# A change to a kernel

A Trainium2 kernel in Tile for eight cores. Each change is traced through the code before it is run; then its result is given, and at the end why.

## The inputs

From the reference program:

~~~python
kernel_name = 'mk_adj_preln_d2_adj_r2_608ef7'
_drawn_inputs = setup_float32
def setup_float32(seed: int=0):
    np.random.seed(seed)
    _w = jnp.asarray
    def _rec_inputs():
        import jax
        import jax.numpy as jnp
        _gk = jax.random.key(0)
        x = -0.0002928 + 1 * jax.random.normal(jax.random.fold_in(_gk, 1), (4096, 256), jnp.float32)
        _a = jax.random.bernoulli(jax.random.fold_in(_gk, 2), 0.000976562, (4096, 4096))
        _a = jnp.logical_or(_a, jnp.swapaxes(_a, -1, -2))
        _a = jnp.logical_or(_a, jnp.eye(4096, dtype=bool))
        _af = _a.astype(jnp.float32)
        adj = _af
        return (x, adj)
    x, adj = _rec_inputs()
    def _L0_gnn_setup():
        import jax, jax.numpy as jnp
        import numpy as np
        N = 4096
        D = 256
        L = 2
        NEG_SLOPE = 0.01
        def _gat_layer(x, W, adj):
            proj = x @ W
            Wh, Ws = jnp.split(proj, 2, axis=-1)
            scores = Wh @ Ws.T
            a = jax.nn.softmax(scores, axis=-1) * adj
            out = a @ Wh
            out = out + x
            return jax.nn.leaky_relu(out, NEG_SLOPE)
        key = jax.random.key(0)
        k1, k2, k3 = jax.random.split(key, 3)
        inputs = jax.random.normal(k1, (N, D), dtype=jnp.float32)
        adj = jax.random.randint(k2, (N, N), 0, 2).astype(jnp.float32)
        W_stack = jax.random.normal(k3, (L, D, 2 * D), dtype=jnp.float32) * (1.0 / np.sqrt(D))
        return {'inputs': inputs, 'adj': adj, 'W_stack': W_stack}
    _L0_gnn_all = _L0_gnn_setup()
    _L0_gnn_in = {k: v for k, v in _L0_gnn_all.items() if k in ('W_stack',)}
    del _L0_gnn_all
    def _L1_gnn_setup():
        import jax, jax.numpy as jnp
        import numpy as np
        N = 4096
        IN_C = 256
        OUT_C = 256
        key = jax.random.key(0)
        k1, k2, k3 = jax.random.split(key, 3)
        adj_matrix = jax.random.uniform(k1, (N, N), dtype=jnp.float32)
        x = jax.random.uniform(k2, (N, IN_C), dtype=jnp.float32)
        weight = jax.random.uniform(k3, (IN_C, OUT_C), dtype=jnp.float32) / 4 - 0.125
        return {'x': x, 'adj_matrix': adj_matrix, 'weight': weight}
    _L1_gnn_all = _L1_gnn_setup()
    _L1_gnn_in = {k: v for k, v in _L1_gnn_all.items() if k in ('weight',)}
    del _L1_gnn_all
    return {'x': x, 'adj': adj, 'L0_gnn_W_stack': _L0_gnn_in['W_stack'], 'L1_gnn_weight': _L1_gnn_in['weight']}
def setup_float32(seed=0):
    import zlib
    import numpy as np
    out = dict(_drawn_inputs(seed))
    spreads = {}
    factors = {'L0_gnn_W_stack': 3.848}
    for name, (base, spread) in spreads.items():
        noise = np.random.default_rng([zlib.crc32(name.encode()), seed]).standard_normal(out[name].shape)
        drawn = base * np.exp(spread * noise) if base else spread * noise
        out[name] = jnp.asarray(drawn.astype(out[name].dtype))
    for name, factor in factors.items():
        out[name] = (out[name] * factor).astype(out[name].dtype)
    return out
def setup_inputs():
    return {k: jnp.asarray(v).astype(jnp.bfloat16) for k, v in setup_float32(0).items()}
~~~

## The kernel

This version passes the check below.

~~~python
from contextlib import ExitStack
import concourse.bass as bass
import concourse.tile as tile
from concourse import mybir
from concourse.libnrt import PhysicalAddress, get_dma_mask_from_physical, logical_to_physical_core_id
BF = mybir.dt.bfloat16
HF = mybir.dt.float16
F32 = mybir.dt.float32
U32 = mybir.dt.uint32
AF = mybir.ActivationFunctionType
ALU = mybir.AluOpType
AX = mybir.AxisListType
ET = mybir.EngineType
N, D, R, T = 4096, 256, 8, 4
P = 128
EPS = 1e-5
SLOPE = 0.01
def input_shard_spec():
    rows = (("core_a", "core_b", "hbm"), None)
    return {"x": rows, "adj": rows}
def kernel(tc, ins, outs):
    nc = tc.nc
    out = outs[0]
    with ExitStack() as es_:
        pool = lambda name, bufs: es_.enter_context(tc.sbuf_pool(name=name, bufs=bufs))
        pspool = lambda name, bufs: es_.enter_context(tc.psum_pool(name=name, bufs=bufs))
        const, keep, work, ework = pool("const", 1), pool("keep", 1), pool("work", 2), pool("ework", 3)
        adjp, small, snd_p, hTp = pool("adjp", 4), pool("small", 3), pool("snd_p", 4), pool("hTp", 4)
        ep = pool("ep", 4)
        ps_s, ps_t, ps_o = pspool("ps_s", 4), pspool("ps_t", 2), pspool("ps_o", 2)
        kh = [[keep.tile([P, R, D], HF, name=f"kh{l}_{c}") for c in range(T)] for l in range(2)]
        ks = [[keep.tile([P, R, D], HF, name=f"ks{l}_{c}") for c in range(T)] for l in range(2)]
        gg = [keep.tile([P, R, D], HF, name=f"gg{c}") for c in range(T)]
        og = [kh[0][c][:].bitcast(BF) for c in range(T)]
        cc = es_.enter_context(tc.collective(
            replica_groups=[list(range(R))], shared_outs=[a[:] for a in (*kh[0], *kh[1], *ks[0], *ks[1], *gg)], sems=24,
        ))
        es_.enter_context(tc.manual_schedule(engines={ET.PE, ET.DVE, ET.Activation, ET.Pool, ET.SP}))
        nc.scalar.preload_act_table_set("natural_log_exp_and_others")
        x0 = keep.tile([P, T, D], BF, name="x0")
        xv = ins["x"].rearrange("(q p e) d -> p q e d", p=P, e=2)
        nc.sync.dma_start(out=x0[:, 0, :], in_=xv[:, 0, 0, :])
        wst = [const.tile([P, 2, 512], BF, name=f"wst{l}") for l in range(2)]
        wv = ins["L0_gnn_W_stack"].rearrange("l (k p) e -> l p k e", p=P)
        nc.sync.dma_start(out=wst[0][:], in_=wv[0])
        nc.sync.dma_start(out=x0[:, 1, :], in_=xv[:, 0, 1, :])
        nc.sync.dma_start(out=x0[:, 2:T, :], in_=xv[:, 1, :, :])
        adj = [None] * T
        def rows_of(t):
            return ins["adj"].rearrange("(q p e) n -> q e p n", p=P, e=2)[t // 2, t % 2]
        def load_adj(t, q=None, h=None):
            q = q or nc.gpsimd
            if h != 1:
                adj[t] = adjp.tile([P, N], BF, name="adj")
            src = rows_of(t)
            if h is None:
                q.dma_start(out=adj[t][:], in_=src)
                return
            cut = lambda a: a.rearrange("p (r h f) -> p r h f", r=R, h=2)[:, :, h, :]
            q.dma_start(out=cut(adj[t][:]), in_=cut(src))
        load_adj(0, nc.sync)
        zw = nc.const_aps.tensor(1.0, [P, 512], BF)
        ident = const.tile([P, P], BF, name="ident")
        nc.gpsimd.memset(ident[:], 0.0)
        nc.gpsimd.affine_select(
            out=ident[:], in_=ident[:], compare_op=ALU.not_equal, fill=1.0, base=0,
            pattern=[[-1, P]], channel_multiplier=1,
        )
        identh = const.tile([P, P], HF, name="identh")
        nc.vector.tensor_copy(identh[:], ident[:])
        identf = const.tile([P, P], F32, name="identf")
        nc.vector.tensor_copy(identf[:], ident[:])
        eps_t = const.tile([P, 1], F32, name="eps_t")
        nc.vector.memset(eps_t[:], EPS)
        warm = ps_o.tile([P, 512], F32, name="o")
        def keep_warm(k, w=512):
            for _ in range(k):
                nc.tensor.matmul(warm[:, 0:w], zw[:, 0:P], zw[:, 0:w], start=True, stop=True)
        keep_warm(7)
        at = [[keep.tile([P, R // 2, P, 2], BF, name=f"at{t}_{c}")[:] for c in range(T)] for t in range(T)]
        plain = (0,)
        pair = [gg[2 + q][:].bitcast(BF) for q in range(2)]
        resid = [[keep.tile([P, D], HF, name=f"res{t}") for t in range(T)]] * 2
        xr = [keep.tile([P, D], F32, name=f"xr{t}") for t in range(T)]
        qt = [[keep.tile([P, 2, P], HF, name=f"qt{t}") for t in range(T)]] * 2
        yown = [keep.tile([P, D], HF, name=f"yown{t}") for t in range(T)]
        fo = [y[:].bitcast(BF) for y in yown]
        dinv = keep.tile([P, T], F32, name="dinv")
        ldinv = keep.tile([P, T], F32, name="ldinv")
        deg = keep.tile([P, T], F32, name="deg")
        rdinv = keep.tile([P, T], F32, name="rdinv")
        def bcast(dst, src, sem):
            dst = dst if isinstance(dst, bass.AP) else dst[:]
            src = src if isinstance(src, bass.AP) else src[:]
            inc = cc.remote_dma_broadcast_einops(dst, src, remote_sem=cc.sems[sem], repeat="R p f -> S p R f")
            cc.wait_inc(cc.sems[sem], inc, acquire=[dst])
        def proj_a(l, t, early=0):
            tp = {0: ps_t, 1: ps_s, 2: ps_o}[early].tile([P, 2, P], HF, name=("tp", "s", "o")[early])
            for k in range(2):
                nc.tensor.transpose(tp[:, k, :], resid[l][t][:, k * P:(k + 1) * P], identh[:])
            hT = hTp.tile([P, 2, P], HF, name="hT")
            if l:
                nc.scalar.activation(out=hT[:], in_=tp[:], func=AF.Copy)
            else:
                nc.vector.tensor_copy(hT[:], tp[:])
            return hT
        def send_wh(l, t, snd):
            bcast(kh[l][t], snd[:, 0:D], 16 + l * T + t)
        def proj_b(l, t, hT, early=False):
            if early:
                pw, pj = (ps_s.tile([P, D], F32, name="s")[:] for _ in range(2))
            else:
                both = (ps_t if l else ps_o).tile([P, 512], F32, name="tp" if l else "o")
                pw, pj = both[:, D:], both[:, 0:D]
            snd = snd_p.tile([P, 512], HF, name="snd")
            for m in range(2):
                for k in range(2):
                    nc.tensor.matmul(
                        pw[:, m * P:(m + 1) * P], wst[l][:, k, D + m * P:D + (m + 1) * P], hT[:, k, :],
                        start=k == 0, stop=k == 1,
                    )
            if early:
                nc.scalar.activation(out=snd[:, D:], in_=pw, func=AF.Copy)
                bcast(ks[l][t], snd[:, D:], l * T + t)
            for k in range(2):
                nc.tensor.matmul(pj, hT[:, k, :], wst[l][:, k, 0:D], start=k == 0, stop=k == 1)
            if not early:
                nc.scalar.activation(out=snd[:, D:], in_=pw, func=AF.Copy)
                bcast(ks[l][t], snd[:, D:], l * T + t)
            nc.scalar.activation(out=snd[:, 0:D], in_=pj, func=AF.Copy)
            if not early:
                send_wh(l, t, snd)
            return snd
        def proj_c(l, t, snd):
            tq = ps_o.tile([P, 2, P], HF, name="o")
            for k in range(2):
                nc.tensor.transpose(tq[:, k, :], snd[:, k * P:(k + 1) * P], identh[:])
            nc.vector.tensor_copy(qt[l][t][:], tq[:])
        def by_rank(a, t):
            flat = a.rearrange("p k i h -> p (k i h)")
            return flat.rearrange("p (k h i) -> p k h i", h=2, i=P) if t in plain else a.rearrange("p k i h -> p k h i")
        def adj_tr(t, c, dve=False):
            tp = ps_t.tile([P, R, P], BF, name="tp")
            for r in range(R):
                o = r * 512 + c // 2 * 256 + c % 2
                nc.tensor.transpose(tp[:, r, :], adj[t][:, o:o + 2 * P - 1:2], ident[:])
            if dve:
                nc.vector.tensor_copy(by_rank(at[t][c], t), tp[:].rearrange("p (k h) i -> p k h i", h=2))
            else:
                nc.scalar.activation(
                    out=by_rank(at[t][c], t), in_=tp[:].rearrange("p (k h) i -> p k h i", h=2), func=AF.Copy
                )
        mv = small.tile([P, T, 2], F32, name="mv0")
        lv = small.tile([P, T], F32, name="lv0")
        sc = small.tile([P, T], F32, name="sc0")
        cent = [work.tile([P, D], F32, name="f32p" if t % 2 else "f32w") for t in range(T)]
        def ln_bn(t):
            bst = small.tile([P, 6], F32, name="ln_st")
            nc.vector.bn_stats(out=bst[:], in_=x0[:, t, :])
            nc.vector.bn_aggr(out=mv[:, t, :], in_=bst[:])
        def ln_rstd(a, b):
            nc.scalar.activation(out=lv[:, a:b], in_=mv[:, a:b, 1], func=AF.Ln, bias=eps_t[:])
            nc.scalar.activation(out=sc[:, a:b], in_=lv[:, a:b], func=AF.Exp, scale=-0.5)
        def ln_cent(t):
            nc.vector.tensor_scalar(
                out=cent[t][:], in0=x0[:, t, :], scalar1=mv[:, t, 0:1], scalar2=0.0, op0=ALU.subtract, op1=ALU.max
            )
        def ln_mul(t):
            nc.vector.tensor_scalar(out=resid[0][t][:], in0=cent[t][:], scalar1=sc[:, t:t + 1], scalar2=None, op0=ALU.mult)
        snds = []
        ln_bn(0)
        ln_rstd(0, 1)
        ln_cent(0)
        ln_mul(0)
        keep_warm(2, P)
        ln_bn(1)
        ln_rstd(1, 2)
        hT = proj_a(0, 0, True)
        keep_warm(4, P)
        snds.append(proj_b(0, 0, hT, True))
        ln_cent(1)
        ln_bn(2)
        ln_mul(1)
        keep_warm(2, P)
        ln_rstd(2, 3)
        hT = proj_a(0, 1, True)
        ln_cent(2)
        ln_bn(3)
        ln_mul(2)
        keep_warm(2, P)
        snds.append(proj_b(0, 1, hT, True))
        ln_rstd(3, 4)
        send_wh(0, 0, snds[0])
        load_adj(1, h=0)
        send_wh(0, 1, snds[1])
        proj_c(0, 0, snds[0])
        da = [keep.tile([P, D], F32, name=f"da{t}") for t in range(T - 1)]
        djunk = const.tile([P, 16, 64], BF, name="djunk")
        degq = keep.tile([P, 2, 4], F32, name="degq")
        dspread = keep.tile([P, 2, 4, 32], HF, name="dspread")
        ones = const.tile([P, 1], HF, name="ones")
        nc.gpsimd.memset(ones[:], 1.0)
        fold = const.tile([P, 32], F32, name="fold")
        nc.vector.reduce_sum(fold[:], ident[:].rearrange("p (b j) -> p j b", j=32), axis=AX.X)
        def degree_pool(t, b):
            a = da[t]
            nc.gpsimd.tensor_tensor(
                out=a[:], in0=adj[t][:, 0:D] if b == 1 else a[:], in1=adj[t][:, b * D:(b + 1) * D], op=ALU.add
            )
        def load_blocks(t):
            adj[t] = adjp.tile([P, N], BF, name="adj")
            blk = adj[t][:].rearrange("p (k a j) -> p k a j", a=4, j=64)
            src = rows_of(t).rearrange("(a i) (k b j) -> a b i k j", a=4, b=4, j=64)
            nc.gpsimd.memset(blk[0:32, 0, 0, 0:2], 0.0)
            for b in range(4):
                for a in range(4):
                    nc.sync.dma_start(out=blk[b * 32:(b + 1) * 32, :, a, :], in_=src[a, b])
        def block_tr(t, q, h):
            rs = slice(h * 4, h * 4 + 4)
            blk = adj[t][:].bitcast(U32).rearrange("p (r q f) -> p q r f", r=R, q=2)
            nc.vector.transpose(pair[q][:, rs].bitcast(U32), blk[:, q, rs, :])
            if h:
                view = pair[q].rearrange("p r (i e) -> p r i e", e=2)
                for e in range(2):
                    nc.gpsimd.tensor_copy(
                        at[t][2 * q + e],
                        view[:, :, :, e].rearrange("p (k h) i -> p k i h", h=2),
                    )
        def degree_q(t, a):
            src = adj[t][:].rearrange("p (k a j) -> p k a j", a=4, j=64)[:, :, a, :]
            nc.scalar.activation(out=djunk[:], in_=src, func=AF.Copy, accum_out=degq[:, t - 2, a:a + 1])
        def degree_sum(t):
            nc.scalar.activation(
                out=djunk[:, 0:4, :], in_=da[t][:].rearrange("p (a j) -> p a j", j=64), func=AF.Copy,
                accum_out=deg[:, t:t + 1],
            )
        def dinv_of(src, a, b):
            d1 = small.tile([P, T], F32, name="d1")
            nc.scalar.activation(out=d1[:, a:b], in_=src, func=AF.Ln, bias=1.0)
            nc.scalar.activation(out=dinv[:, a:b], in_=d1[:, a:b], func=AF.Exp, scale=-0.5)
            nc.scalar.activation(out=ldinv[:, a:b], in_=d1[:, a:b], func=AF.Copy, scale=-0.5)
            nc.scalar.activation(out=rdinv[:, a:b], in_=d1[:, a:b], func=AF.Exp, scale=0.5)
        def degree_spread():
            nc.vector.reduce_sum(degq[:, 0, :], da[2][:].rearrange("p (a j) -> p a j", a=4), axis=AX.X)
            for k in range(2):
                nc.vector.tensor_tensor(
                    out=dspread[:, k], in0=fold[:].unsqueeze(1).to_broadcast([P, 4, 32]),
                    in1=degq[:, k, :].unsqueeze(2).to_broadcast([P, 4, 32]), op=ALU.mult,
                )
        def degree_fin():
            pd = ps_o.tile([P, 2], F32, name="o")
            for k in range(2):
                nc.tensor.matmul(
                    pd[:, k:k + 1], dspread[:, k].rearrange("p a j -> p (a j)"), ones[:], start=True, stop=True
                )
            nc.vector.tensor_copy(deg[:, 2:T], pd[:])
            dinv_of(deg[:, 2:T], 2, T)
        order = ((0, 0), (0, 1), (1, 0), (1, 1), (0, 2), (1, 2), (0, 3), (2, 0), (1, 3), (2, 1), (2, 2), (2, 3))
        order2 = ((0, 0), (1, 0), (0, 1), (1, 1), (0, 2), (2, 0), (0, 3), (1, 2), (2, 1), (1, 3), (2, 2), (2, 3))
        items = [(l, *a) for l in range(2) for a in (*(order, order2)[l], *((3, c) for c in range(T)))]
        where = {it: [j for j in items if j[:2] == it[:2]].index(it) for it in items}
        viadma = (19, 21)
        starts = [[m for m in range(2, 8 * T) if m - (4 if m in viadma else 2) == n] for n in range(8 * T)]
        area = dict(i=0)
        ahead = (18,)
        scratch = {items[n]: nc.dram_tensor(f"scr{n}", (4, P, D), HF) for n in viadma}
        late = ((1, T - 1),)
        direct = ((0, T - 1), (1, T - 1))
        st = {}
        def s_stage(l, t, c, mid=None, pre=None):
            s = [ps_s.tile([P, 512], F32, name="s") for _ in range(2)]
            if (l, t) not in st:
                st[l, t] = dict(nm=keep.tile([P, T], F32, name=f"nm{l}{t}"), ls=keep.tile([P, 2 * T], F32, name=f"ls{l}{t}"), obs=[])
            d = st[l, t]
            i = where[l, t, c]
            nm = d["nm"]
            hm = small.tile([P, 2], F32, name="hm")
            for h in range(2):
                for k in range(2):
                    nc.tensor.matmul(
                        s[h][:], qt[l][t][:, k, :],
                        ks[l][c][:, h::2, k * P:(k + 1) * P], start=k == 0, stop=k == 1,
                    )
                nc.vector.reduce_max(hm[:, h:h + 1], s[h][:], axis=AX.X, negate=True)
                if mid and h == 0:
                    mid()
            nc.vector.tensor_tensor(out=nm[:, i:i + 1], in0=hm[:, 0:1], in1=hm[:, 1:2], op=ALU.min)
            if pre:
                pre()
            e = ep.tile([P, R // 2, P, 2], HF, name="e")
            moved = (l, t, c) in scratch
            ev = e[:].rearrange("p k i h -> p (k i h)")
            for h in range(2):
                eo, ei = by_rank(e[:], t)[:, :, h], s[h][:].rearrange("p (k i) -> p k i", i=P)
                if moved:
                    eo = ev.rearrange("p (b k j h) -> p k b j h", b=4, k=4, h=2)[:, :, :, :, h]
                    ei = s[h][:].rearrange("p (k b j) -> p k b j", b=4, k=4)
                nc.scalar.activation(
                    out=eo, in_=ei, func=AF.Exp, bias=nm[:, i:i + 1], accum_out=d["ls"][:, h * T + i:h * T + i + 1]
                )
            if moved:
                scr = scratch[l, t, c]
                nc.sync.dma_start(out=scr.ap().rearrange("b p x -> p b x"), in_=ev.rearrange("p (b x) -> p b x", b=4))
                if "t" not in area:
                    area["t"] = adjp.tile([P, N], BF, name="adj")[:].bitcast(HF).rearrange("p (s x) -> p s x", s=4)
                blk = area["t"][:, area["i"] % 3]
                area["i"] += 1
                nc.sync.dma_start(out=blk, in_=scr.ap().rearrange("b (i a) x -> (b i) (a x)", a=4))
                return blk
            return e
        def t_tr(e, t):
            tp = ps_t.tile([P, R // 2, P, 2], HF, name="tp")
            if t in plain:
                for r in sorted(range(R), key=lambda r: r % 2):
                    nc.tensor.transpose(by_rank(tp[:], t)[:, r // 2, r % 2], by_rank(e[:], t)[:, r // 2, r % 2], identh[:])
                return tp
            for k in range(R // 2):
                nc.tensor.transpose(
                    tp[:, k].rearrange("p i h -> p (i h)").bitcast(F32),
                    e[:, k].rearrange("p i h -> p (i h)").bitcast(F32), identf[:],
                )
            return tp
        def t_blocks(n):
            tr = area["t"][:, 3]
            nc.vector.transpose(
                tr.bitcast(U32).rearrange("p (k i a) -> p k a i", k=4, a=4),
                es.pop(n).bitcast(U32).rearrange("p (a k j) -> p k a j", a=4, k=4),
            )
            pts[n] = t_mul(*items[n], tr.rearrange("p (k i h) -> p k i h", k=4, h=2))
        def t_mul(l, t, c, tp):
            pt = ework.tile([P, R // 2, P, 2], HF, name="pt")
            nc.vector.tensor_tensor(out=pt[:], in0=tp if isinstance(tp, bass.AP) else tp[:], in1=at[t][c], op=ALU.mult)
            return pt
        def o_stage(l, t, c, pt):
            o = ps_o.tile([P, D], F32, name="o")
            for r in range(R):
                nc.tensor.matmul(o[:], by_rank(pt[:], t)[:, r // 2, r % 2], kh[l][c][:, r, :], start=r == 0, stop=r == R - 1)
            obs = st[l, t]["obs"]
            if len(obs) < T - 1 or (l, t) not in direct:
                ob = work.tile([P, D], F32, name=f"ob{len(obs)}")
                i = len(obs)
                scaled = "wl" in st[l, t] and (l, t) not in late
                st[l, t].setdefault("scaled", set()).update([i] * scaled)
                nc.scalar.activation(
                    out=ob[:], in_=o[:], func=AF.Copy, scale=st[l, t]["wl"][:, i:i + 1] if scaled else 1.0
                )
                obs.append(ob)
                return None
            return o
        def weights_a(l, t):
            d = st[l, t]
            d["nmin"] = small.tile([P, 1], F32, name="nmin")
            nc.vector.tensor_reduce(out=d["nmin"][:], in_=d["nm"][:], axis=AX.X, op=ALU.min)
            d["w"] = small.tile([P, 2, T], F32, name="w")
            for h in range(2):
                nc.scalar.activation(out=d["w"][:, h, :], in_=d["nm"][:], func=AF.Exp, scale=-1.0, bias=d["nmin"][:])
        def weights_b(l, t):
            d = st[l, t]
            junk = small.tile([P, 2 * T], F32, name="junk")
            lt = small.tile([P, 1], F32, name="lt")
            nc.vector.scalar_tensor_tensor(
                out=junk[:], in0=d["w"][:].rearrange("p h c -> p (h c)"), scalar=1.0, in1=d["ls"][:],
                op0=ALU.mult, op1=ALU.mult, accum_out=lt[:],
            )
            rl = small.tile([P, 1], F32, name="rl")
            nc.vector.reciprocal(rl[:], lt[:])
            wl = small.tile([P, T], F32, name="wl")
            nc.vector.tensor_scalar(out=wl[:], in0=d["w"][:, 0, :], scalar1=rl[:], scalar2=None, op0=ALU.mult)
            d["wl"] = wl
            d["acc"] = resid[l][t]
        def partial(l, t, i):
            d = st[l, t]
            na = hTp.tile([P, D], F32, name="acc")
            if (l, t) in late:
                nc.vector.scalar_tensor_tensor(
                    out=na[:], in0=d["obs"][i][:], scalar=d["wl"][:, i:i + 1], in1=d["acc"][:], op0=ALU.mult, op1=ALU.add
                )
            else:
                ob = d["obs"][i]
                if i not in d["scaled"]:
                    nc.gpsimd.tensor_scalar(
                        out=ob[:], in0=ob[:], scalar1=d["wl"][:, i:i + 1], scalar2=0.0, op0=ALU.mult, op1=ALU.add
                    )
                nc.gpsimd.tensor_tensor(out=na[:], in0=ob[:], in1=d["acc"][:], op=ALU.add)
            d["acc"] = na
        def finish(l, t, o):
            d = st[l, t]
            if o is None:
                pre = d["acc"]
            else:
                pre = work.tile([P, D], F32, name="f32p")
                nc.vector.scalar_tensor_tensor(
                    out=pre[:], in0=o[:], scalar=d["wl"][:, T - 1:T], in1=d["acc"][:], op0=ALU.mult, op1=ALU.add
                )
            if l == 0:
                nc.vector.scalar_tensor_tensor(out=resid[1][t][:], in0=pre[:], scalar=SLOPE, in1=pre[:], op0=ALU.mult, op1=ALU.max)
            else:
                d["pre"] = pre
        def finish_x(t):
            pre = st[1, t]["pre"]
            xo = work.tile([P, D], F32, name="f32w")
            if t == T - 1:
                nc.vector.scalar_tensor_tensor(out=xo[:], in0=pre[:], scalar=SLOPE, in1=pre[:], op0=ALU.mult, op1=ALU.max)
                nc.vector.tensor_tensor(out=xr[t][:], in0=xo[:], in1=x0[:, t, :], op=ALU.add)
            else:
                nc.scalar.activation(out=xo[:], in_=pre[:], func=AF.Relu, scale=1.0 - SLOPE)
                nc.gpsimd.tensor_scalar(out=pre[:], in0=pre[:], scalar1=SLOPE, scalar2=0.0, op0=ALU.mult, op1=ALU.add)
                nc.gpsimd.tensor_tensor(out=pre[:], in0=pre[:], in1=x0[:, t, :], op=ALU.add)
                nc.gpsimd.tensor_tensor(out=xr[t][:], in0=xo[:], in1=pre[:], op=ALU.add)
        def finish_f(t):
            d = st[1, t]
            bst = small.tile([P, 6], F32, name="ln_st")
            nc.vector.bn_stats(out=bst[:], in_=xr[t][:])
            mv = small.tile([P, 2], F32, name="g_mv")
            nc.vector.bn_aggr(out=mv[:], in_=bst[:])
            lv = small.tile([P, 1], F32, name="g_lv")
            nc.scalar.activation(out=lv[:], in_=mv[:, 1:2], func=AF.Ln, bias=eps_t[:])
            sc = small.tile([P, 1], F32, name="g_sc")
            nc.scalar.activation(out=sc[:], in_=lv[:], func=AF.Exp, scale=-0.5, bias=ldinv[:, t:t + 1])
            cen = work.tile([P, D], F32, name="f32w")
            nc.vector.tensor_scalar(
                out=cen[:], in0=xr[t][:], scalar1=mv[:, 0:1], scalar2=0.0, op0=ALU.subtract, op1=ALU.max
            )
            d["g"] = (cen, sc)
        def finish_g(t):
            cen, sc = st[1, t]["g"]
            g = work.tile([P, D], HF, name="g")
            nc.scalar.activation(out=g[:], in_=cen[:], func=AF.Copy, scale=sc[:])
            return g
        def y_a(t, g):
            tp = (ps_t if t else ps_o).tile([P, 2, P], HF, name="tp" if t else "o")
            for k in range(2):
                nc.tensor.transpose(tp[:, k, :], g[:, k * P:(k + 1) * P], identh[:])
            gT = hTp.tile([P, 2, P], HF, name="hT")
            if t == 1:
                nc.scalar.activation(out=gT[:], in_=tp[:], func=AF.Copy)
            else:
                nc.vector.tensor_copy(gT[:], tp[:])
            return gT
        def y_b(t, gT):
            py = ps_t.tile([P, D], F32, name="tp")
            for k in range(2):
                nc.tensor.matmul(py[:], gT[:, k, :], wg[:, k, :], start=k == 0, stop=k == 1)
            nc.scalar.activation(out=yown[t][:], in_=py[:], func=AF.Copy)
            bcast(gg[t], yown[t], 8 + t)
        last_of = {(l, t): max(n for n, i in enumerate(items) if i[:2] == (l, t)) for l in range(2) for t in range(T)}
        zt = [None] * T
        def own_term(t):
            w = wide[:, t, :]
            nc.vector.scalar_tensor_tensor(
                out=w, in0=xr[t][:], scalar=rdinv[:, t:t + 1], in1=yown[t][:], op0=ALU.mult, op1=ALU.add
            )
            return w
        def own_split(t):
            w = own_term(t)
            parts = [wide[:, 4, :].bitcast(BF)[:, k * D:(k + 1) * D] for k in range(2)]
            nc.vector.tensor_copy(parts[0], w)
            nc.vector.tensor_tensor(out=parts[1], in0=w, in1=parts[0], op=ALU.subtract)
            return parts
        def z_own(t, parts):
            for p in parts:
                nc.tensor.matmul(zt[t][:], ident[:], p, start=False, stop=False)
        done = {}
        def z_part(t, c, first=False):
            done[t] = done.get(t, 0) + 1
            for r in range(R):
                nc.tensor.matmul(
                    zt[t][:], by_rank(at[t][c], t)[:, r // 2, r % 2], gg[c][:, r, :], start=first and r == 0, stop=done[t] == T and r == R - 1
                )
        def z_fin(t, w=None):
            zx = zt[t]
            if w is not None:
                zx = work.tile([P, D], F32, name="f32p")
                nc.vector.tensor_tensor(out=zx[:], in0=zt[t][:], in1=w, op=ALU.add)
            nc.vector.scalar_tensor_tensor(
                out=fo[t], in0=zx[:], scalar=dinv[:, t:t + 1], in1=xr[t][:], op0=ALU.mult, op1=ALU.max
            )
        es, pts = {}, {}
        tps = {}
        def t_first(n):
            tps[n] = t_tr(es.pop(n), items[n][1])
        def t_last(n):
            pts[n] = t_mul(*items[n], tps.pop(n))
        def t_step(n):
            t_first(n)
            t_last(n)
        def between(n):
            if n == 1:
                adj_tr(1, 1)
            if n >= 2:
                if n not in viadma and n not in ahead:
                    t_first(n)
                run_stages("a")
        NI = len(items)
        adj_tr(0, 0, True)
        adj_tr(0, 1)
        hT = proj_a(0, 2, 2)
        es[0] = s_stage(*items[0], mid=lambda: proj_c(0, 1, snds[1]), pre=lambda: snds.append(proj_b(0, 2, hT)))
        ln_cent(3)
        ln_mul(3)
        es[1] = s_stage(*items[1], pre=lambda: adj_tr(0, 2))
        hT = proj_a(0, 3, 2)
        t_step(0)
        aq = [None, None, None, (0, 3), (1, 2), (1, 3)]
        dq = [(t, b) for t in (0, 1, 2) for b in range(1, N // D)]
        stages = []
        def run_stages(only=""):
            ready = [a for a in stages if not only or a[0] == only]
            stages[:] = [a for a in stages if only and a[0] != only]
            for kind, t_, arg in ready:
                if kind[0] == "w":
                    stages.append((kind[1:], t_, arg))
                elif kind == "l":
                    l_, t_ = t_
                    finish(l_, t_, None)
                    if l_:
                        finish_x(t_)
                    stages.append((("wa", "wwwf" if t_ == 0 else "wwwz")[l_], t_, None))
                elif kind == "a":
                    stages.append(("wb" if only else "b", t_, proj_a(1, t_)))
                elif kind == "b":
                    stages.append(("wc", t_, proj_b(1, t_, arg)))
                elif kind == "c":
                    proj_c(1, t_, arg)
                elif kind == "z":
                    continue
                elif kind == "f":
                    stages.append(("g", t_, finish_f(t_)))
                elif kind == "g":
                    stages.append(("wwwya", t_, finish_g(t_)))
                elif kind == "ya":
                    stages.append(("yb", t_, y_a(t_, arg)))
                else:
                    y_b(t_, arg)
        ends = {last_of[k]: k for k in last_of}
        for n in range(NI - 2):
            lt_prev, lt_cur, lt_next = ends.get(n - 1), ends.get(n), ends.get(n + 1)
            run_stages()
            if lt_next:
                weights_a(*lt_next)
            if lt_cur:
                weights_b(*lt_cur)
                partial(*lt_cur, 0)
                partial(*lt_cur, 1)
            if n < 2:
                if n == 1:
                    t_step(1)
                    o_stage(*items[0], pts.pop(0))
                    adj_tr(1, 0, True)
            if n in ahead:
                t_step(n)
            if not starts[n]:
                between(n)
            for i, m in enumerate(starts[n]):
                es[m] = s_stage(*items[m], pre=None if i else lambda: between(n))
            if n in viadma:
                t_blocks(n)
            if n >= 2 and n not in viadma and n not in ahead:
                t_last(n)
            run_stages()
            if n >= 2:
                o = o_stage(*items[n - 1], pts.pop(n - 1))
                if lt_cur:
                    partial(*lt_cur, T - 2)
                if o is not None:
                    finish(*lt_prev, o)
                    stages.append(("wa", lt_prev[1], None))
                elif lt_prev:
                    partial(*lt_prev, T - 1)
                    stages.append(("wl", lt_prev, None))
            if n == 0:
                snds.append(proj_b(0, 3, hT))
            if n == 1:
                load_adj(1, h=1)
                load_blocks(2)
                nc.gpsimd.dma_start(out=wst[1][:], in_=wv[1])
                wg = const.tile([P, 2, D], BF, name="wg")
                nc.gpsimd.dma_start(out=wg[:], in_=ins["L1_gnn_weight"].rearrange("(k p) e -> p k e", p=P))
                load_blocks(3)
            if n in (2, 3):
                proj_c(0, n, snds[n])
            if 1 < n < len(aq) and aq[n]:
                adj_tr(*aq[n], n % 2 == 0)
            for _ in range({6: 0, 7: 1, 8: 0, 9: 0, 10: 0, 11: 1, 12: 0, 14: 2}.get(n, 3)):
                if dq and n >= 2:
                    degree_pool(*dq.pop(0))
            for b in ((0, 1), (2,), (3,), (4,), (5,), (6,), (7,))[n - 6] if 6 <= n < 13 else ():
                block_tr(2 + b // 4, b // 2 % 2, b % 2)
            if n in (14, 17, 19, 21):
                degree_q(3, (14, 17, 19, 21).index(n))
            if n in (18, 20):
                degree_sum((n - 18) // 2)
            if n == 25:
                degree_spread()
            if n == 26:
                degree_fin()
            if n == 22:
                dinv_of(deg[:, 0:2], 0, 2)
        l3 = (1, T - 1)
        weights_a(*l3)
        t_step(NI - 2)
        finish_f(1)
        o_stage(*items[NI - 3], pts.pop(NI - 3))
        t_step(NI - 1)
        g1 = finish_g(1)
        weights_b(*l3)
        partial(*l3, 0)
        partial(*l3, 1)
        o_stage(*items[NI - 2], pts.pop(NI - 2))
        partial(*l3, 2)
        gT1 = y_a(1, g1)
        o = o_stage(*items[NI - 1], pts.pop(NI - 1))
        finish(*l3, o)
        finish_x(3)
        y_b(1, gT1)
        zt[0] = ps_s.tile([P, D], F32, name="s")
        z_part(0, 0, True)
        finish_f(3)
        for t in (1, 2, 3):
            zt[t] = ps_s.tile([P, D], F32, name="s")
        z_part(1, 0, True)
        g3 = finish_g(3)
        finish_f(2)
        z_part(2, 0, True)
        z_part(3, 0, True)
        gT3 = y_a(3, g3)
        g2 = finish_g(2)
        z_part(0, 1)
        y_b(3, gT3)
        gT2 = y_a(2, g2)
        z_part(1, 1)
        y_b(2, gT2)
        z_part(2, 1)
        z_part(3, 1)
        wide = adjp.tile([P, N], BF, name="adj")[:].bitcast(F32).rearrange("p (k d) -> p k d", d=D)
        own = own_split(3)
        ow = [own_term(t) for t in range(3)]
        z_part(0, 3)
        z_part(0, 2)
        z_fin(0, ow[0])
        z_own(3, own)
        z_part(1, 2)
        z_part(1, 3)
        z_fin(1, ow[1])
        z_part(2, 2)
        z_part(2, 3)
        z_fin(2, ow[2])
        z_part(3, 2)
        z_part(3, 3)
        z_fin(3)
        ov = out.rearrange("(r q p e) d -> q e p r d", r=R, p=P, e=2)
        for arm in tc.SwitchCoreId([ET.Pool, ET.SP], n=128):
            me = arm.logical % R
            home = arm.logical - me
            phys = [logical_to_physical_core_id(home + r, arm.node_id_4) for r in range(R)]
            masks = [get_dma_mask_from_physical(p, phys[0]) for p in phys]
            to = PhysicalAddress.from_phys(phys[0])
            if me:
                for t in range(T):
                    cc.remote_dma(
                        og[t][:, me, :], fo[t], remote_sem=cc.sems[12 + t],
                        pid=to.pnc, routing_id=to.rid, dma_engine_mask=masks[me],
                    )
                continue
            for t in (0, 1, 2):
                nc.sync.dma_start(out=ov[t // 2, t % 2, :, 0, :], in_=fo[t])
                if t == 2:
                    nc.sync.dma_start(out=ov[1, 1, :, 0, :], in_=fo[3])
                for u in ((t,), (t,), (2, 3))[t]:
                    cc.wait_inc(cc.sems[12 + u], sum(m.bit_count() for m in masks[1:]), acquire=[og[u][:, 1:, :]])
                    nc.sync.dma_start(out=ov[u // 2, u % 2, :, 1:, :], in_=og[u][:, 1:, :])
~~~

## The check

Each version is built for the chip and then run in the instruction-level simulator with its race detector on. The run must end, and the outputs must be finite and agree with the reference within bounds. A version can fail by a data race, a semaphore race, a deadlock, NaN or inf, wrong values, a read of memory that it has not written, or a refusal by the build. The simulator fills memory that was never written with NaN and refuses most reads of bytes that still belong to an earlier tile. Tile gives a tile its slot at its first write; tiles of one tag take their slots in the order in which the code first writes them, while other ready work may be reordered; a deadlock over slots is found when the kernel is built.

## Change 1, to the kernel above

~~~diff
--- before.py
+++ after.py
@@ -256,13 +256,13 @@
             nc.vector.tensor_copy(deg[:, 2:T], pd[:])
             dinv_of(deg[:, 2:T], 2, T)
         order = ((0, 0), (0, 1), (1, 0), (1, 1), (0, 2), (1, 2), (0, 3), (2, 0), (1, 3), (2, 1), (2, 2), (2, 3))
-        order2 = ((0, 0), (1, 0), (0, 1), (1, 1), (0, 2), (2, 0), (0, 3), (1, 2), (2, 1), (1, 3), (2, 2), (2, 3))
+        order2 = ((0, 0), (1, 0), (0, 1), (1, 1), (0, 2), (2, 0), (1, 2), (0, 3), (2, 1), (1, 3), (2, 2), (2, 3))
         items = [(l, *a) for l in range(2) for a in (*(order, order2)[l], *((3, c) for c in range(T)))]
         where = {it: [j for j in items if j[:2] == it[:2]].index(it) for it in items}
         viadma = (19, 21)
         starts = [[m for m in range(2, 8 * T) if m - (4 if m in viadma else 2) == n] for n in range(8 * T)]
         area = dict(i=0)
-        ahead = (18,)
+        ahead = ()
         scratch = {items[n]: nc.dram_tensor(f"scr{n}", (4, P, D), HF) for n in viadma}
         late = ((1, T - 1),)
         direct = ((0, T - 1), (1, T - 1))
@@ -515,7 +515,7 @@
                     finish(l_, t_, None)
                     if l_:
                         finish_x(t_)
-                    stages.append((("wa", "wwwf" if t_ == 0 else "wwwz")[l_], t_, None))
+                    stages.append((("wa", "wwf" if t_ == 0 else "wwwz")[l_], t_, None))
                 elif kind == "a":
                     stages.append(("wb" if only else "b", t_, proj_a(1, t_)))
                 elif kind == "b":
@@ -527,7 +527,7 @@
                 elif kind == "f":
                     stages.append(("g", t_, finish_f(t_)))
                 elif kind == "g":
-                    stages.append(("wwwya", t_, finish_g(t_)))
+                    stages.append(("wwya", t_, finish_g(t_)))
                 elif kind == "ya":
                     stages.append(("yb", t_, y_a(t_, arg)))
                 else:
~~~

### Trace

1. Hunks in order.
 - `order2`: items 22 and 23 swap, so n=22 is (1,1,2) and n=23 is (1,0,3). This touches `last_of`, the tags `ob0`..`ob3` (work, 2 slots), `acc` (hTp, 4) and `e` (ep, 4).
 - `ahead = ()`: item 18 loses its early `t_step`. This touches tags `tp`, `pt` and `e`.
 - `"wwwf"` becomes `"wwf"` for t=0, which moves `finish_f(0)`.
 - `"wwwya"` becomes `"wwya"`, which moves `y_a(0)`.

2. Index tables. Layer 1 starts at n=16: 16 (0,0), 17 (1,0), 18 (0,1), 19 (1,1), 20 (0,2), 21 (2,0), 22 (1,2), 23 (0,3), 24 (2,1), 25 (1,3), 26 (2,2), 27 (2,3), 28..31 (3,c). `viadma` items 19 and 21 keep their identity, and both have t outside `plain`. `last_of[(1,0)]` goes from 22 to 23; the others hold at 25, 27, 31. `where` still yields 0..3 in c order for each t.

3. Item 18. Does anything consume it before it exists? `es[18]` is made at n=16. At n=18 `starts[18]=[20]`, so `between(18)` runs as `pre` and now takes `t_first(18)`; after it `if n >= 2 and n not in viadma and n not in ahead` runs `t_last(18)`. `pts.pop(18)` comes at n=19. Each runs exactly once, so this closes.

4. Slots of `e`. The write order is 16, 17, 19, 18, 21, 20, 22, 23. Tile 17 is read by `t_first(17)` at n=17, before tile 20 is written at n=18. Tile 23 at n=21 takes 18's, read at n=18. For `tp`, `proj_b(1,3)` runs at the start of n=18 and its two ACT copies precede the exponentials of item 20, so two slots suffice.

5. Softmax weights of (1,0). `s_stage(23)` is at n=21; it writes the last column of `nm` and `ls`. `weights_a(1,0)` moves to n=22 and `weights_b` to n=23. Both follow their producers. `partial(…,0)` and `partial(…,1)` at n=23 use obs from o_stage(16) and o_stage(18); `partial(…,2)` uses o_stage(20), done at n=21. o_stage(23) at n=24 finds `wl` and is scaled, so `partial(…,3)` skips the multiply. For (1,1), obs come at n=18, 20, 23 before the partials of n=25.

6. `ob0` has two slots. It is held by (1,0) from n=17 and by (1,1) from n=18. (1,2) writes its `ob0` in o_stage(21) at n=22, while `partial(1,0,0)`, the reader that frees the first slot, is now written at n=23. Is that a cycle? The ACT copy waits for Pool's `partial(1,0,0)`. Pool waits for DVE's `weights_b(1,0)`. That needs `d["w"]`, from ACT's `weights_a` at the start of n=22, ahead of the waiting copy, and `ls`, from n=21.
 DVE work before `weights_b`: reductions of item 24 and `t_last(22)`. Their inputs are PE results; the PE needs `s` and `tp` slots, freed by earlier ACT and DVE work. Pool's earlier work, `degree_pool`, needs only adjacency and `da`. Nothing in the chain sits behind the blocked copy, so with each engine in its own order the wait resolves. It is a stall, provided slots are not assigned in one global trace order.

7. Other `ob` tags. `ob1` of (1,2) is at n=25, after the n=23 partial. `ob2` of (1,2) is at n=27, and `ob3` at n=28. `ob0` of (1,3) at n=29 follows `partial(1,1,0)` at n=25.

8. Tag `acc`. (1,0) takes four slots at n=23 and n=24. Its last is read by `finish_x(0)` in the middle of n=25 ("wl" at 24, "l" from the first `run_stages` of 25). (1,1) writes its fourth `acc` tile at n=26, after that read, so a slot is free.

9. Stages for t=0. "wwf" is appended mid n=25; "wf" and "f" at n=26; `finish_f(0)` at n=27 start; `finish_g(0)` mid n=27; "wya" and "ya" at n=28; `y_a` at n=29 start; `y_b(0)` mid n=29, inside the loop, whose last n is 29. `gg[0]` is therefore broadcast before `z_part(0, 0, True)`. `ldinv[:, 0]` is written at n=22. `f32w` at n=27 holds `cen`, read by `finish_g(0)` before `finish_x(1)` writes its own, and the stage list has "g" ahead of "l".

10. Weighing. Data and stage counts are consistent. The riskiest access is the third `ob0` write at n=22; it is closed by `weights_a` preceding it on ACT, with `weights_b` and `partial` on other engines. A slot deadlock is a residual possibility; a pass is expected.

Verdict before the run: it passes the check (chance of passing: 73 in 100).

### Result

The version passed the check.

## Why change 1 passed

A near version read memory that it had not written, or went out of bounds:

~~~text
concourse.bass_interp.WorkerFailure: Worker process crashed during simulation: 1 (exit code 1), 2 (exit code 1), 3 (exit code 1), 4 (exit code 1), 5 (exit code 1), 6 (exit code 1), 7 (exit code 1), 8 (exit code 1)
Worker 1 raised RuntimeError: Attempt to read data for sbuf tensor gg0_146 (id: 22) accessed memory that's uninitialized
(The other workers' errors are in this exception's `raised`, and on stderr.)
~~~

From that version to this one:

~~~diff
--- before.py
+++ after.py
@@ -516,5 +516,5 @@
                     if l_:
                         finish_x(t_)
-                    stages.append((("wa", "wwwf" if t_ == 0 else "wwwz")[l_], t_, None))
+                    stages.append((("wa", "wwf" if t_ == 0 else "wwwz")[l_], t_, None))
                 elif kind == "a":
                     stages.append(("wb" if only else "b", t_, proj_a(1, t_)))
@@ -528,5 +528,5 @@
                     stages.append(("g", t_, finish_f(t_)))
                 elif kind == "g":
-                    stages.append(("wwwya", t_, finish_g(t_)))
+                    stages.append(("wwya", t_, finish_g(t_)))
                 elif kind == "ya":
                     stages.append(("yb", t_, y_a(t_, arg)))
~~~

The weak place is the length of the stage chain for tile 0 of layer 1. Moving `(0, 3)` behind `(1, 2)` moves `last_of[(1, 0)]` from 22 to 23, so `("wl", lt_prev, None)` is appended at n=24 and `finish` runs in the second `run_stages()` of n=25.

With `"wwf"`, `finish_f(0)` runs first at n=27 and `finish_g(0)` second. With `"wwya"`, `y_a` runs first at n=29 and `y_b` second. `for n in range(NI - 2)` ends at n=29, and nothing after the loop calls `run_stages()` or `y_b` for tile 0.

The near version differs only in these two strings. With `"wwwf"`, `finish_f` falls in the second call of n=27 and `finish_g` in the first of n=28. With `"wwwya"` the entry is only `"ya"` when the loop ends. `y_a(0)` and `y_b(0)` never run, so `bcast(gg[t], yown[t], 8 + t)` is never issued for t=0. `z_part(0, 0, True)` then reads `gg[0]`, the tensor `gg0_146` in the message. The old order finished one n earlier, which protected the longer strings. The deciding rule comes from the code.

On a chip. No chip run of this version is shown, and a pass in the simulator leaves that open.

The trace in hindsight. The forecast was right. Step 9 decided it: it ran the chain to `y_b(0)` at n=29, the last trip, and the near version's message confirms that this edge matters. Recounting the index tables and `ob` writes gives the same values.

Step 10 ranked the third `ob0` write as riskiest, though the stage chain was the tighter place. The doubt in step 6, "provided slots are not assigned in one global trace order", rested on an unknown of the builder. The pass settles it for this code: the ACT copy at n=22 waits for `partial(1, 0, 0)` written at n=23, and the build accepts it.

To carry over. When a reordering moves the last item of a tile in a loop that drains delayed stages, recount every stage call up to the last trip, and check that the call which fills the later-read buffer still falls inside the loop.
